# A change to a kernel

A Trainium2 kernel in raw Bass. Each change is traced through the code before it is run; then its result is given, and at the end why.

## The inputs

From the reference program:

~~~python
kernel_name = 'mk_vit_tower_d2_tok_img1024_r4_d17c4e'
~~~

The reference program's inputs, by name, type and shape:

~~~text
x: float32 [16, 3, 96, 96]
L0_tok_W: float32 [256, 768]
L0_tok_b: float32 [256]
L0_tok_cls_token: float32 [1, 1, 256]
L0_tok_pos_embed: float32 [1, 37, 256]
L0_attn_W_kv: float32 [256, 64]
L0_attn_g_kv: float32 [64]
L0_attn_W_kdec: float32 [64, 256]
L0_attn_W_vdec: float32 [64, 256]
L0_attn_W_q: float32 [256, 128]
L0_attn_W_qdec: float32 [128, 256]
L0_attn_W_krope: float32 [256, 512]
L0_attn_W_qrope: float32 [128, 512]
L0_attn_W_o: float32 [256, 256]
L0_ffn_shared_up: float32 [1, 256, 1024]
L0_ffn_shared_down: float32 [1, 1024, 256]
L0_ffn_routed_up: float32 [8, 256, 1024]
L0_ffn_routed_down: float32 [8, 1024, 256]
L0_ffn_router_w: float32 [256, 8]
L1_attn_w_in: float32 [256, 256]
L1_attn_w_x: float32 [256, 96]
L1_attn_w_dt: float32 [64, 256]
L1_attn_b_dt: float32 [256]
L1_attn_A_log: float32 [256, 16]
L1_attn_Dp: float32 [256]
L1_ffn_gate_weight: float32 [64, 256]
L1_ffn_e_bias: float32 [64]
L1_ffn_w1: float32 [64, 128, 256]
L1_ffn_w2: float32 [64, 256, 128]
L1_ffn_w3: float32 [64, 128, 256]
L1_ffn_shared_gate: float32 [256, 256]
L1_ffn_shared_up: float32 [256, 256]
L1_ffn_shared_down: float32 [256, 256]
~~~

## The kernel

This version passes the check below. Parts that the changes do not touch are left out, as marked.

~~~python
from contextlib import ExitStack
import numpy as np
import concourse.bass as bass
from concourse import mybir
F32 = mybir.dt.float32
BF16 = mybir.dt.bfloat16
ALU = mybir.AluOpType
ACT = mybir.ActivationFunctionType
AX = mybir.AxisListType
P = 128
B = 16
T = 37
NT = B * T
NTILE = -(-NT // P)
ROWS = [min(P, NT - P * t) for t in range(NTILE)]
NPAD = NTILE * P
HALF = NT // 2
D = 256
KP = 768 // P
LN_EPS = 1e-5
RMS_EPS = 1e-6
NH, HD, RD = 16, 16, 32
R_KV, R_Q = 64, 128
SCALE = float(HD + RD) ** -0.5
IMGS = 3
GR = IMGS * T
GROUPS = [(g * GR, min(GR, NT - g * GR)) for g in range(-(-NT // GR))]
NG = len(GROUPS)
MASKED = -1e30
SCR_ROPE = 16 * NT + NG * NH * 32 + 4 * NT + 2 * NT + 4 * P
E0, F0 = 9, 1024
FT0 = F0 // P
K0 = 2
SLOTS0 = 2
SHARED = SLOTS0
TS = 2 * P
ITEMS0 = (K0 * NT + (E0 - 1) * (TS - 1)) // TS
CHUNKS = -(-NT // TS)
NS = 16
R_DT = 64
DT_MIN, DT_MAX = 0.001, 0.1
E1, F1 = 66, 128
NR1, NGRP, TOPG, TOPK = 64, 8, 4, 8
CAP = 256
SCALE1 = 2.5
SLOTS1 = 3
NI = 72
W1C = 2 * 2 * F1 + D
REMOVED = -3e38
def vit_tower(nc, A, out):
    ctx = ExitStack()
    with ctx:
        def sb(name, shape, dt=F32):
            return ctx.enter_context(nc.sbuf_tensor(name, shape, dt))
        def sem(name):
            return ctx.enter_context(nc.semaphore(name))
        PS = ctx.enter_context(nc.psum_tensor("PS", [P, 8, 512], F32))
# ... lines 58 to 70 left out
        before = sb("before", [P, 8, 8])
# ... lines 72 to 82 left out
        b_dt = sb("b_dt", [P, 2])
# ... lines 84 to 88 left out
        SCR = 22800
        scratch = sb("scratch", [P, SCR])
        def views(*shapes):
            at, out_ = 0, []
            for rows, shape in shapes:
                n = int(np.prod(shape))
                v = scratch[0:rows, at:at + n]
                if len(shape) > 1:
                    names = "abcd"[:len(shape)]
                    v = v.rearrange(f"p ({' '.join(names)}) -> p {' '.join(names)}",
                                    **{c: s for c, s in zip(names[1:], shape[1:])})
                out_.append(v)
                at += n
            assert at <= SCR, at
            return out_
# ... lines 104 to 127 left out
        by_expert = nc.dram_tensor("by_expert", (ITEMS0 + SLOTS0, 2, P, D), F32, kind="Internal").ap()
# ... lines 129 to 148 left out
        BA = 4
        (u, dt, dtu, spa, spb, bT, cT, dtl, inpT, rest, barA, hs, hc, du) = views(
            (P, (2, NT)), (P, (2, NT)), (P, (2, NT)), (P, (2, NT)), (P, (2, NT)),
            (NS, (NT,)), (NS, (NT,)), (R_DT, (NT,)), (NS, (NT,)), (NS, (2, NT)),
            (P, (BA, NT)), (P, (2, NT)), (P, (4, NT)), (P, (2, NT)))
        inp3 = sb("inp3", [96, NT], BF16)
        c3 = sb("c3", [96, NT], BF16)
        mid_b = sb("mid_b", [NS, NT], BF16)
# ... lines 157 to 187 left out
        dve_step = sem("dve_step")
# ... lines 189 to 218 left out
        u_mm, u_ready, dtl_mm, dtl_ready = sem("u_mm"), sem("u_ready"), sem("dtl_mm"), sem("dtl_ready")
        b_mm, b_ready, c_mm, c_ready = sem("b_mm"), sem("b_ready"), sem("c_mm"), sem("c_ready")
        dt_mm, sp_abs, sp_ln, sp_max = sem("dt_mm"), sem("sp_abs"), sem("sp_ln"), sem("sp_max")
        dt_ready, dtu_ready, a_exp, a_ready = sem("dt_ready"), sem("dtu_ready"), sem("a_exp"), sem("a_ready")
        c3_ready, inp3_ready = sem("c3_ready"), sem("inp3_ready")
        g_mm, inp_ready, ring_ready, du_ready = sem("g_mm"), sem("inp_ready"), sem("ring_ready"), sem("du_ready")
        barA_ready, ib_mm, cb_mm, scanned = sem("barA_ready"), sem("ib_mm"), sem("cb_mm"), sem("scanned")
        hc_ready, hc_used, yscan_mm = sem("hc_ready"), sem("hc_used"), sem("yscan_mm")
        r1_mm, sig_ready, chosen_ready, pos_mm = sem("r1_mm"), sem("sig_ready"), sem("chosen_ready"), sem("pos_mm")
        w1_in = [sem(f"w1_in{s}") for s in range(SLOTS1)]
        count_mm, active_ready, place_mm, onehot_ready, lists_mm, lists_ready = (
            sem(n) for n in ("count_mm", "active_ready", "place_mm", "onehot_ready", "lists_mm", "lists_ready"))
        gu_mm, silu_ready, hT_ready = sem("gu_mm"), sem("silu_ready"), sem("hT_ready")
        y1_mm, y1_taken, out_done = sem("y1_mm"), sem("y1_taken"), sem("out_done")
        block = ctx.enter_context(nc.Block())
        YG = [(0, 1), (2, 3), (4,)]
        def spread_keys(copy, g, j):
            c0, rows = GROUPS[g]
            r = slice(32 * j, 32 * j + 32)
            return copy(keys[g % 2][r, :, j, 0:rows], qk[r, 1, :, :, c0:c0 + rows].rearrange("p m a n -> p (m a) n"))
        @block.sync
        def _(sp):
            for k in range(KP):
                sp.dma_start(patches[:, k, :], A["patchesT"][k]).then_inc(patch_in[k], 16)
                sp.dma_start(wtok[:, k, :], A["W_tok"][k]).then_inc(patch_in[k], 16)
            sp.dma_start(rowsel, A["rowsel"]).then_inc(pos_in, 16)
            sp.dma_start(posb, A["posb"]).then_inc(pos_in, 16)
            sp.dma_start(ident[:, :], A["ident"]).then_inc(ident_in, 16)
            for dst, name in ((wkv[:, :, :], "wkv"), (wq[:, :, :], "wq"), (g_kv[:, :], "g_kv"),
                              (ones64[:, :], "ones64"), (wkac, "wkac"), (cosT[:, :], "cosT"),
                              (sinT[:, :], "sinT"), (wvdec[:, :], "wvdec"), (wo[:, :, :], "wo"),
                              (maskb[:, :, :], "maskb"), (identb[:, :], "identb")):
                sp.dma_start(dst, A[name]).then_inc(attn_in, 16)
            sp.wait_ge(embed_mm, NTILE)
            for dst, name in ((wqa, "wqa"), (wqb, "wqb"), (wkar, "wkar"), (wkbr, "wkbr")):
                sp.dma_start(dst, A[name]).then_inc(attn2_in, 16)
            for dst, name in ((rw0[:, :, :], "rw0"), (gw1[:, :, :], "gw1"), (e_bias[:, :], "e_bias"),
                              (before[:, :, :], "before"), (onesb[:, :], "onesb"), (upperb[:, :], "upperb"),
                              (validb[:, :], "validb"), (upto[:, :], "upto"), (place[:, :], "place"),
                              (numbers[:, :], "numbers")):
                sp.dma_start(dst, A[name]).then_inc(route_in, 16)
            for dst, name in ((w_in[:, :, :], "w_in"), (w_x[:, :, :], "w_x"), (w_dt[:, :], "w_dt"),
                              (b_dt[:, :], "b_dt"), (a_log[:, :, :], "a_log"), (d_p[:, :], "d_p"),
                              (sel[:, :, :], "sel")):
                sp.dma_start(dst, A[name]).then_inc(scan_in, 16)
            sp.dma_start(w0dn[:, SHARED], A["w0dn"][0]).then_inc(dn_in[SHARED], 16)
            sp.wait_ge(rope_mm, 8)
            sp.dma_start(w0up[:, SHARED], A["w0up"][0]).then_inc(up_in[SHARED], 16)
            for s in range(2):
                sp.dma_start(w1s[:, s, :], A["w1"][NR1 + s]).then_inc(w1_in[s], 16)
            sp.wait_ge(items_ready, 1)
            iters0 = sp.value_load(items[0:1, ITEMS0 + SLOTS0:ITEMS0 + SLOTS0 + 1], min_val=2, max_val=ITEMS0 // SLOTS0)
            for s in range(SLOTS0):
                e = sp.value_load(items[0:1, s:s + 1], min_val=1, max_val=E0 - 1)
                sp.dma_start(w0up[:, s], A["w0up"][e]).then_inc(up_in[s], 16)
                sp.dma_start(w0dn[:, s], A["w0dn"][e]).then_inc(dn_in[s], 16)
            with sp.Fori(0, iters0 - 1) as i:
                for s in range(SLOTS0):
                    e = sp.value_load(items[0:1, bass.ds(i * SLOTS0 + (SLOTS0 + s), 1)], min_val=1, max_val=E0 - 1)
                    sp.wait_ge(up_mm, i * (SLOTS0 * 4) + (FT0 + (s + 1) * 4))
                    sp.dma_start(w0up[:, s], A["w0up"][e]).then_inc(up_in[s], 16)
                    sp.wait_ge(y_mm, i * SLOTS0 + (3 + s + 1))
                    sp.dma_start(w0dn[:, s], A["w0dn"][e]).then_inc(dn_in[s], 16)
            sp.wait_ge(lists_ready, 1)
            iters = sp.value_load(lists[0:1, 2 * NI:2 * NI + 1], min_val=2, max_val=-(-NR1 // SLOTS1))
            for s in range(SLOTS1):
                if s < 2:
                    sp.wait_ge(y1_mm, 3 * (s + 1))
                e = sp.value_load(lists[0:1, s:s + 1], min_val=0, max_val=NR1 - 1)
                sp.dma_start(w1s[:, s, :], A["w1"][e]).then_inc(w1_in[s], 16)
            with sp.Fori(0, iters - 1) as i:
                for s in range(SLOTS1):
                    e = sp.value_load(lists[0:1, bass.ds(i * SLOTS1 + (SLOTS1 + s), 1)], min_val=0, max_val=NR1 - 1)
                    sp.wait_ge(y1_mm, i * (SLOTS1 * 3) + (6 + (s + 1) * 3))
                    sp.dma_start(w1s[:, s, :], A["w1"][e]).then_inc(w1_in[s], 16)
            for t in range(NTILE):
                sp.wait_ge(y1_taken, iters * (3 * SLOTS1) + (6 + t // 2 + 1))
                sp.dma_start(out[t * P:t * P + ROWS[t], :], h[0:ROWS[t], t, :]).then_inc(out_done, 16)
            sp.wait_ge(out_done, 16 * NTILE)
        @block.gpsimd
        def _(pool):
            nc.gpsimd.memset(vpad[:, :, :, HD:32], 0.0).then_inc(v_ones, 1)
            nc.gpsimd.memset(zeros[:, :], 0.0).then_inc(zeros_ready, 1)
            pool.wait_ge(embed_mm, NTILE)
            nc.gpsimd.memset(keys[0], 0.0)
            for idx in range(8):
                which, m = idx // 4, idx % 4
                pool.wait_ge(rope_read, idx + 1)
                r = rt[:, idx % 2]
                nc.gpsimd.tensor_tensor(qk[:, which, m, 0, :], r[:, 0, :], r[:, 1, :], ALU.subtract)
                nc.gpsimd.tensor_tensor(qk[:, which, m, 1, :], r[:, 2, :], r[:, 3, :], ALU.add).then_inc(rope_done, 1)
            pool.wait_ge(rope_mm, 8)
            pool.wait_ge(kvn_ready, 1)
            nc.gpsimd.memset(keys[1], 0.0).then_inc(keys_zero, 1)
            pool.wait_ge(keys_zero, 1)
            pool.wait_ge(zeros_ready, 1)
            rows_by_expert = by_expert.rearrange("i j p d -> (i j p) d")
            part = (ITEMS0 + SLOTS0) * TS // SLOTS0
# ... lines 317 to 319 left out
            for u in range(2 * NG):
                rows = GROUPS[u // 2][1]
                x = u % 2
                pool.wait_ge(sums_ready, u + 1)
                nc.gpsimd.tensor_tensor(prob[0:rows, u % 3, :, 0:rows], prob[0:rows, u % 3, :, 0:rows],
                                        rsum[0:rows, 8 * x:8 * x + 8].unsqueeze(2).broadcast_to([rows, 8, rows]),
                                        ALU.mult).then_inc(p_ready, 1)
            pool.wait_ge(items_ready, 1)
            iters0 = pool.value_load(items[0:1, ITEMS0 + SLOTS0:ITEMS0 + SLOTS0 + 1], min_val=2, max_val=ITEMS0 // SLOTS0)
            for s in range(SLOTS0):
                pool.wait_ge(y_out[s], 16)
            pool.wait_ge(slots_ready, 1)
            for t in range(NTILE):
                for k in range(K0):
                    nc.gpsimd.indirect_dma_start(
                        rows_by_expert, bass.IndirectOffsetOnAxis(ap=slots[0:ROWS[t], k, t:t + 1], axis=0),
                        xn[0:ROWS[t], t, :], None).then_inc(sorted_out, 16)
            pool.wait_ge(sorted_out, 16 * NTILE * K0)
            for s in range(SLOTS0):
                pool.dma_start(xe[:, s, :].rearrange("p (j d) -> p j d", j=2),
                               by_expert[s].rearrange("j p d -> p j d")).then_inc(xe_in[s], 16)
            with pool.Fori(0, iters0) as i:
                for s in range(SLOTS0):
                    pool.wait_ge(xeT_mm, i * SLOTS0 + (s + 1))
                    pool.dma_start(xe[:, s, :].rearrange("p (j d) -> p j d", j=2),
                                   by_expert[i * SLOTS0 + (SLOTS0 + s)].rearrange("j p d -> p j d")).then_inc(xe_in[s], 16)
                    pool.wait_ge(y_taken, i * SLOTS0 + (6 + s + 1))
                    pool.dma_start(by_expert[i * SLOTS0 + s].rearrange("j p d -> p j d"),
                                   ysb[:, s, :].rearrange("p (j d) -> p j d", j=2)).then_inc(y_out[s], 16)
            for s in range(SLOTS0):
                pool.wait_ge(xe_in[s], iters0 * 16 + 16)
            for s in range(SLOTS0):
                pool.wait_ge(y_out[s], iters0 * 16 + 16)
            pool.sem_inc(y_all_out, 1)
            pool.wait_ge(y_all_out, 1)
            for t in range(NTILE):
                for k in range(K0):
                    nc.gpsimd.indirect_dma_start(
                        yg[0:ROWS[t], k, t, :], None, rows_by_expert,
                        bass.IndirectOffsetOnAxis(ap=slots[0:ROWS[t], k, t:t + 1], axis=0)).then_inc(yg_in[t], 16)
        @block.scalar
        def _(act):
            steps = [0]
            def link(ins):
                steps[0] += 1
                ins.then_inc(act_step, 1)
                act.wait_ge(act_step, steps[0])
            def layernorm(l):
                act.wait_ge(var_ready, l + 1)
                nc.scalar.activation(std[:, :], mv[:, :, 1], ACT.Sqrt, bias=LN_EPS).then_inc(std_ready, 1)
                act.wait_ge(xT_mm, l + 1)
                nc.scalar.copy(xT[:, 1, :], PS[:, 2:4, :].rearrange("p b n -> p (b n)")[:, 0:NPAD]).then_inc(xT_hi, 1)
            layernorm(0)
            act.wait_ge(qc_mm, 1)
            nc.scalar.copy(qc.rearrange("p (b n) -> p b n", b=2), PS[:, 2:4, 0:HALF]).then_inc(qc_ready, 1)
            act.wait_ge(kv_ready, 1)
            nc.scalar.activation(sq, kv_sb, ACT.Square).then_inc(sq_ready, 1)
            act.wait_ge(ms_mm, 1)
            nc.scalar.activation(rms.rearrange("p (b n) -> p b n", b=2), PS[0:R_KV, 4:6, 0:HALF], ACT.Sqrt,
                                 bias=RMS_EPS).then_inc(rms_ready, 1)
            act.wait_ge(v_ones, 1)
            for i in range(NG // 2):
# ... lines 382 to 392 left out
            def keys_of(g):
                if g >= 2:
                    act.wait_ge(s_mm, 2 * g - 2)
                spread_keys(nc.scalar.copy, g, 0)
                spread_keys(nc.scalar.copy, g, 1).then_inc(keys_act, 1)
            def exps(u):
                rows = GROUPS[u // 2][1]
                p = prob[0:rows, u % 3, :, 0:rows]
                act.wait_ge(s_shift, u + 1)
                nc.scalar.activation(p, p, ACT.Exp, scale=SCALE).then_inc(exp_ready, 1)
                if u % 2 and u // 2 + 2 < NG:
                    keys_of(u // 2 + 2)
# ... lines 405 to 429 left out
            act.wait_ge(r0_shift, 1)
            nc.scalar.activation(lg0[:, :, :], lg0[:, :, :], ACT.Exp).then_inc(r0_exp, 1)
            for f in range(FT0):
                z = f % 2
# ... lines 434 to 445 left out
            act.wait_ge(scan_in, 7 * 16)
            nc.scalar.activation(a_neg[:, :, :], a_log[:, :, :], ACT.Exp).then_inc(a_exp, 1)
            act.wait_ge(u_mm, 1)
            for c in range(2):
                last = nc.scalar.copy(u[:, c, :].rearrange("p (b n) -> p b n", b=2), PS[:, 2 * c:2 * c + 2, 0:HALF])
            last.then_inc(u_ready, 1)
            act.wait_ge(dtl_mm, 1)
            nc.scalar.copy(dtl.rearrange("p (b n) -> p b n", b=2), PS[0:R_DT, 4:6, 0:HALF]).then_inc(dtl_ready, 1)
            act.wait_ge(b_mm, 1)
            nc.scalar.copy(bT.rearrange("p (b n) -> p b n", b=2), PS[0:NS, 6:8, 0:HALF]).then_inc(b_ready, 1)
            act.wait_ge(c_mm, 1)
            nc.scalar.copy(cT.rearrange("p (b n) -> p b n", b=2), PS[0:NS, 4:6, 0:HALF]).then_inc(c_ready, 1)
            act.wait_ge(sp_max, 1)
            link(nc.scalar.activation(spa, spb, ACT.Abs))
            link(nc.scalar.activation(spa, spa, ACT.Exp, scale=-1.0))
            nc.scalar.activation(spa, spa, ACT.Ln, bias=1.0).then_inc(sp_ln, 1)
            act.wait_ge(dt_ready, 1)
            act.wait_ge(a_ready, 1)
            act.wait_ge(ring_ready, 1)
            for n in range(NS):
                for c in range(2):
                    k = 2 * n + c
                    if k >= BA:
                        act.wait_ge(scanned, k - BA + 1)
                    nc.scalar.activation(barA[:, k % BA, :].rearrange("p (b t) -> p b t", b=B)[:, :, 1:T],
                                         dt[:, c, :].rearrange("p (b t) -> p b t", b=B)[:, :, 1:T], ACT.Exp,
                                         scale=a_neg[:, c, n:n + 1]).then_inc(barA_ready, 1)
            layernorm(3)
            act.wait_ge(r1_mm, 1)
            nc.scalar.activation(scores[:, :, :].rearrange("p t e -> p (t e)"), PS[:, 7, 0:NTILE * NR1],
                                 ACT.Sigmoid).then_inc(sig_ready, 1)
            def silu_of(x):
                for n in range(2):
                    act.wait_ge(gu_mm, x * 2 + (n + 1))
                    nc.scalar.activation(silu_g[:, n, :], PS[:, 2 * n, 0:HALF], ACT.Silu).then_inc(silu_ready, 1)
# ... lines 481 to 488 left out
        def _(dve):
            steps = [0]
            def step(ins):
                steps[0] += 1
                ins.then_inc(dve_step, 1)
            def settle():
                dve.wait_ge(dve_step, steps[0])
            def link(ins):
                step(ins)
                settle()
            def layernorm(l):
                for t in range(NTILE):
                    step(nc.vector.bn_stats(stats[:, t, :], h[:, t, :]))
                settle()
                for t in range(NTILE):
                    last = nc.vector.bn_aggr(mv[:, t, :], stats[:, t, :])
                last.then_inc(var_ready, 1)
                dve.wait_ge(std_ready, l + 1)
                link(nc.vector.reciprocal(rstd[:, :], std[:, :]))
                for t in range(NTILE):
                    nc.vector.tensor_scalar(xn[:, t, :], h[:, t, :], mv[:, t, 0:1], rstd[:, t:t + 1],
                                            ALU.subtract, ALU.mult).then_inc(xn_ready, 1)
                dve.wait_ge(xT_mm, l + 1)
                nc.vector.tensor_copy(xT[:, 0, :], PS[:, 0:2, :].rearrange("p b n -> p (b n)")[:, 0:NPAD]).then_inc(xT_lo, 1)
            def rank_of(score):
                sj = score.unsqueeze(2).broadcast_to([P, NTILE, 8, 8])
                se = score.unsqueeze(3).broadcast_to([P, NTILE, 8, 8])
                step(nc.vector.tensor_tensor(cmp_gt[:, :, :, :], sj, se, ALU.is_gt))
                link(nc.vector.tensor_tensor(cmp_eq[:, :, :, :], sj, se, ALU.is_equal))
                link(nc.vector.tensor_tensor(cmp_eq[:, :, :, :].rearrange("p t e j -> p t (e j)"),
                                             cmp_eq[:, :, :, :].rearrange("p t e j -> p t (e j)"),
                                             before[:, :, :].rearrange("p e j -> p (e j)").unsqueeze(1).broadcast_to([P, NTILE, 64]),
                                             ALU.mult))
                link(nc.vector.tensor_tensor(cmp_gt[:, :, :, :], cmp_gt[:, :, :, :], cmp_eq[:, :, :, :], ALU.add))
                link(nc.vector.tensor_reduce(rank[:, :, :], cmp_gt[:, :, :, :], AX.X, ALU.add))
# ... lines 524 to 540 left out
            def table(tab):
                return tab[:, :].unsqueeze(1).broadcast_to([P, 8, T])
# ... lines 543 to 553 left out
            def keys_of(g):
                if g >= 2:
                    dve.wait_ge(s_mm, 2 * g - 2)
                spread_keys(nc.vector.tensor_copy, g, 2)
                spread_keys(nc.vector.tensor_copy, g, 3).then_inc(keys_dve, 1)
# ... lines 559 to 562 left out
            def shift_scores(u):
# ... lines 564 to 566 left out
                S = PS[0:rows, 2 * x:2 * x + 2, 0:4 * GR].rearrange("p j (m n) -> p j m n", m=4)[:, :, :, 0:rows]
# ... lines 568 to 575 left out
            def sums(u):
                rows = GROUPS[u // 2][1]
                rs = rsum[0:rows, 8 * (u % 2):8 * (u % 2) + 8]
                dve.wait_ge(exp_ready, u + 1)
                if u >= 2:
                    dve.wait_ge(p_ready, u - 1)
                link(nc.vector.tensor_reduce(rs, prob[0:rows, u % 3, :, 0:rows], AX.X, ALU.add))
                nc.vector.reciprocal(rs, rs).then_inc(sums_ready, 1)
# ... lines 584 to 595 left out
            def over_e(v, n=8):
                return v[:, :].unsqueeze(2).broadcast_to([P, NTILE, n])
# ... lines 598 to 669 left out
            dve.wait_ge(a_exp, 1)
            nc.vector.tensor_scalar(a_neg[:, :, :], a_neg[:, :, :], -1.0, None, ALU.mult).then_inc(a_ready, 1)
            nc.vector.memset(barA.rearrange("p r (b t) -> p r b t", b=B)[:, :, :, 0:1], 0.0).then_inc(ring_ready, 1)
            def split3(parts, x):
                link(nc.vector.tensor_copy(parts[0:NS, :], x))
                link(nc.vector.tensor_tensor(rest[:, 0, :], x, parts[0:NS, :], ALU.subtract))
                link(nc.vector.tensor_copy(parts[32:32 + NS, :], rest[:, 0, :]))
                link(nc.vector.tensor_copy(mid_b[:, :], rest[:, 0, :]))
                link(nc.vector.tensor_tensor(rest[:, 1, :], rest[:, 0, :], mid_b[:, :], ALU.subtract))
                return nc.vector.tensor_copy(parts[64:64 + NS, :], rest[:, 1, :])
            dve.wait_ge(c_ready, 1)
            split3(c3, cT).then_inc(c3_ready, 1)
            dve.wait_ge(dt_mm, 1)
            for c in range(2):
                for n, bank in enumerate((2 * c, 2 * c + 1)):
                    last = nc.vector.tensor_scalar(spb[:, c, n * HALF:(n + 1) * HALF], PS[:, bank, 0:HALF],
                                                   b_dt[:, c:c + 1], None, ALU.add)
            last.then_inc(sp_max, 1)
            dve.wait_ge(sp_max, 1)
            dve.wait_ge(sp_ln, 1)
            link(nc.vector.tensor_scalar(spb, spb, 0.0, None, ALU.max))
            link(nc.vector.tensor_tensor(spa, spa, spb, ALU.add))
            nc.vector.tensor_scalar(dt, spa, DT_MAX - DT_MIN, DT_MIN, ALU.mult, ALU.add).then_inc(dt_ready, 1)
            dve.wait_ge(dt_ready, 1)
            dve.wait_ge(u_ready, 1)
            nc.vector.tensor_tensor(dtu, dt, u, ALU.mult).then_inc(dtu_ready, 1)
            for c in range(2):
                last = nc.vector.tensor_scalar(du[:, c, :], u[:, c, :], d_p[:, c:c + 1], None, ALU.mult)
            last.then_inc(du_ready, 1)
            dve.wait_ge(g_mm, 1)
            dve.wait_ge(b_ready, 1)
            nc.vector.tensor_tensor(inpT.rearrange("p (b n) -> p b n", b=2), PS[0:NS, 6:8, 0:HALF],
                                    bT.rearrange("p (b n) -> p b n", b=2), ALU.mult).then_inc(inp_ready, 1)
            dve.wait_ge(inp_ready, 1)
            split3(inp3, inpT).then_inc(inp3_ready, 1)
            IB = PS[:, 3:5, :].rearrange("p b n -> p (b n)")[:, 0:NT]
            CB = PS[:, 5:7, :].rearrange("p b n -> p (b n)")[:, 0:NT]
            for n in range(NS):
                dve.wait_ge(ib_mm, n + 1)
                for c in range(2):
                    k = 2 * n + c
                    dve.wait_ge(barA_ready, k + 1)
                    if k >= 2:
                        dve.wait_ge(hc_ready, k - 1)
                    nc.vector.tensor_tensor_scan(hs[:, c, :], barA[:, k % BA, :], IB, 0.0, ALU.mult, ALU.add).then_inc(scanned, 1)
                dve.wait_ge(cb_mm, n + 1)
                for c in range(2):
                    k = 2 * n + c
                    dve.wait_ge(scanned, k + 1)
                    if k >= 4:
                        dve.wait_ge(hc_used, k - 3)
                    nc.vector.tensor_tensor(hc[:, k % 4, :], hs[:, c, :], CB, ALU.mult).then_inc(hc_ready, 1)
            dve.wait_ge(yscan_mm, 1)
            for t in range(NTILE):
                step(nc.vector.tensor_tensor(h[0:ROWS[t], t, :], PS[0:ROWS[t], t // 2, (t % 2) * D:(t % 2 + 1) * D],
                                             h[0:ROWS[t], t, :], ALU.add))
            settle()
            layernorm(3)
            def hidden(x):
                for n in range(2):
                    dve.wait_ge(silu_ready, x * 2 + (n + 1))
                    nc.vector.tensor_tensor(hT1[:, n * HALF:(n + 1) * HALF], silu_g[:, n, :], PS[:, 2 * n + 1, 0:HALF],
                                            ALU.mult).then_inc(hT_ready, 1)
            def add_output(x, gate):
                for grp, tiles in enumerate(YG):
                    dve.wait_ge(y1_mm, x * 3 + (grp + 1))
                    dve.wait_ge(y1_taken, x * 3 + (grp + 1))
                    for t in tiles:
                        y = PS[0:ROWS[t], 4 + grp, (t % 2) * D:(t % 2 + 1) * D]
                        if gate is None:
                            last = nc.vector.tensor_tensor(h[0:ROWS[t], t, :], y, h[0:ROWS[t], t, :], ALU.add)
                        else:
                            last = nc.vector.scalar_tensor_tensor(h[0:ROWS[t], t, :], y, gate(t), h[0:ROWS[t], t, :],
                                                                  ALU.mult, ALU.add)
                    last.then_inc(y1_taken, 1)
# ... lines 745 to 750 left out
            for t in range(NTILE):
                for g in range(NGRP):
                    step(nc.vector.max(top8g[:, t * NGRP + g, :], sfc[:, t, 8 * g:8 * g + 8]))
            hidden(0)
            settle()
            link(nc.vector.tensor_tensor(gscore[:, :, :].rearrange("p t g -> p (t g)"), top8g[:, :, 0], top8g[:, :, 1], ALU.add))
            rank_of(gscore[:, :, :])
            link(nc.vector.tensor_scalar(gscore[:, :, :], rank[:, :, :], float(TOPG), None, ALU.is_lt))
            link(nc.vector.tensor_tensor(tmp[:, :, :].rearrange("p t (g e) -> p (t g) e", g=NGRP),
                                         sfc[:, :, :].rearrange("p t (g e) -> p (t g) e", g=NGRP),
                                         gscore[:, :, :].rearrange("p t g -> p (t g)").unsqueeze(2).broadcast_to([P, NTILE * NGRP, 8]),
# ... lines 762 to 773 left out
            step(nc.vector.tensor_scalar(active[:, :], PS[0:NR1, 6, 256:257], 0.0, None, ALU.is_gt))
            nc.vector.tensor_scalar(activeb[:, :], PS[0:NR1, 6, 256:257], 0.0, None, ALU.is_gt).then_inc(active_ready, 1)
            dve.wait_ge(place_mm, 1)
            link(nc.vector.tensor_copy(upto_n[:, :], PS[0:NR1, 6, 256:257]))
            nc.vector.tensor_scalar(onehot[:, :], place[:, :], upto_n[:, 0:1], active[:, 0:1], ALU.is_equal,
                                    ALU.mult).then_inc(onehot_ready, 1)
            link(nc.vector.tensor_tensor(scores[:, :, :], scores[:, :, :], chosen[:, :, :], ALU.mult))
            link(nc.vector.tensor_reduce(r5[:, :], scores[:, :, :], AX.X, ALU.add))
# ... lines 782 to 804 left out
        def _(pe):
            mm = nc.tensor.matmul
            def transpose_xn(l):
                if l == 0:
                    pe.wait_ge(ident_in, 16)
                for t in range(NTILE):
                    pe.wait_ge(xn_ready, NTILE * l + t + 1)
                    for c in range(2):
                        last = nc.tensor.transpose(PS[:, 2 * c + t // 4, (t % 4) * P:(t % 4 + 1) * P],
                                                   xn[:, t, c * P:(c + 1) * P], ident[:, :])
                last.then_inc(xT_mm, 1)
                pe.wait_ge(xT_lo, l + 1)
                pe.wait_ge(xT_hi, l + 1)
            def half(n):
                return slice(n * HALF, (n + 1) * HALF)
# ... lines 820 to 840 left out
            pe.wait_ge(qc_ready, 1)
            pe.wait_ge(attn2_in, 4 * 16)
            for idx in range(8):
                which, m, b0 = idx // 4, idx % 4, 4 * (idx % 2)
                if idx == 1:
                    pe.wait_ge(rms_ready, 1)
                if idx >= 2:
                    pe.wait_ge(rope_read, idx - 1)
                if idx == 4:
                    pe.wait_ge(kvn_ready, 1)
                for n in range(2):
                    if which == 0:
# ... lines 853 to 868 left out
            def scores_of(u):
# ... lines 870 to 876 left out
                for m in (2 * x, 2 * x + 1):
                    S = PS[0:rows, m, 0:4 * GR].rearrange("p (j n) -> p j n", j=4)[:, :, 0:rows]
# ... lines 879 to 882 left out
            def transpose_p(u):
                rows = GROUPS[u // 2][1]
                pe.wait_ge(p_ready, u + 1)
                for q in range(2):
                    k = 2 * u + q
                    if k >= 3:
                        pe.wait_ge(pt_ready, k - 2)
                    for y in range(4):
                        last = nc.tensor.transpose(PS[0:rows, 4 + k % 3, y * GR:y * GR + rows], prob[0:rows, u % 3, 4 * q + y, 0:rows],
                                                   ident[0:rows, 0:rows])
                    last.then_inc(pt_mm, 1)
            def times_v(u):
                g, x = divmod(u, 2)
                rows = GROUPS[g][1]
                if x == 0 and g:
                    pe.wait_ge(o_ready, g)
                pe.wait_ge(pt_ready, 2 * u + 2)
                for y in range(8):
                    m, j = 2 * x + y // 4, y % 4
                    last = mm(PS[32 * j:32 * j + 32, 7, m * GR:m * GR + rows], vpad[0:rows, g, 8 * x + y, :],
                              probT[0:rows, x, y, 0:rows], start=True, stop=True)
                last.then_inc(pv_mm, 1)
# ... lines 905 to 950 left out
            def transpose_item(s):
                for j in range(2):
                    for c in range(2):
                        last = nc.tensor.transpose(PS[:, 7, c * TS + j * P:c * TS + (j + 1) * P],
                                                   xe[:, s, j * D + c * P:j * D + (c + 1) * P], ident[:, :])
                last.then_inc(xeT_mm, 1)
# ... lines 957 to 988 left out
            pe.wait_ge(u_ready, 1)
            def project(bank, rows, w, done):
                for n in range(2):
                    for k in range(2):
                        last = mm(PS[0:rows, bank + n, 0:HALF], w_x[:, k, w:w + rows], u[:, k, half(n)], start=k == 0, stop=k == 1)
                last.then_inc(done, 1)
            project(4, R_DT, 0, dtl_mm)
            project(6, NS, R_DT, b_mm)
            pe.wait_ge(dtl_ready, 1)
            for c in range(2):
                for n in range(2):
                    last = mm(PS[:, 2 * c + n, 0:HALF], w_dt[:, c * P:(c + 1) * P], dtl[:, half(n)], start=True, stop=True)
            last.then_inc(dt_mm, 1)
            project(4, NS, R_DT + NS, c_mm)
            pe.wait_ge(b_ready, 1)
            pe.wait_ge(a_ready, 1)
            pe.wait_ge(dtu_ready, 1)
            for n in range(2):
                for k in range(2):
                    last = mm(PS[0:NS, 6 + n, 0:HALF], a_neg[:, k, :], dtu[:, k, half(n)], start=k == 0, stop=k == 1)
            last.then_inc(g_mm, 1)
            for bank in range(3):
                mm(PS[:, bank, :], zerosb[:, 0:P], zerosb[:, :], start=True, stop=False, skip_group_check=True)
            pe.wait_ge(du_ready, 1)
            def add_to_y(src, c):
                for t in range(NTILE):
                    last = mm(PS[0:ROWS[t], t // 2, (t % 2) * D + c * P:(t % 2) * D + (c + 1) * P],
                              src[:, t * P:t * P + ROWS[t]], ident[:, :], start=False, stop=False, skip_group_check=True)
                return last
            def broadcast(bank, row, n, done):
                mm(PS[:, bank, 0:512], sel[:, n, :], row[:, 0:512], start=True, stop=True)
                mm(PS[:, bank + 1, 0:NT - 512], sel[:, n, :], row[:, 512:NT], start=True, stop=True).then_inc(done, 1)
            for c in range(2):
                add_to_y(du[:, c, :], c)
            pe.wait_ge(c3_ready, 1)
            pe.wait_ge(inp3_ready, 1)
            for n in range(NS):
                if n:
                    pe.wait_ge(scanned, 2 * n)
                broadcast(3, inp3, n, ib_mm)
                if n:
                    pe.wait_ge(hc_ready, 2 * n)
                broadcast(5, c3, n, cb_mm)
                if n:
                    for c in range(2):
                        add_to_y(hc[:, (2 * (n - 1) + c) % 4, :], c).then_inc(hc_used, 1)
            pe.wait_ge(hc_ready, 2 * NS)
            for c in range(2):
                add_to_y(hc[:, (2 * (NS - 1) + c) % 4, :], c)
            for bank in range(3):
# ... lines 1039 to 1045 left out
            def expert_up(s, x):
                for n in range(2):
                    for j in range(2):
                        for c in range(2):
                            w = (2 * j + c) * F1
                            last = mm(PS[:, 2 * n + j, 0:HALF], w1s[:, s, w:w + F1], xT[:, c, half(n)], start=c == 0, stop=c == 1)
                    last.then_inc(gu_mm, 1)
            def expert_down(s, x):
                for grp, tiles in enumerate(YG):
                    pe.wait_ge(hT_ready, x * 2 + (1 if grp == 0 else 2))
                    pe.wait_ge(y1_taken, x * 3 + (grp + 1))
                    for t in tiles:
                        last = mm(PS[0:ROWS[t], 4 + grp, (t % 2) * D:(t % 2 + 1) * D],
                                  hT1[:, t * P:t * P + ROWS[t]], w1s[:, s, 4 * F1:4 * F1 + D], start=True, stop=True)
                    last.then_inc(y1_mm, 1)
            for x in range(2):
                pe.wait_ge(w1_in[x], 16)
                expert_up(x, x)
                expert_down(x, x)
# ... lines 1065 to 1082 left out
            iters = pe.value_load(lists[0:1, 2 * NI:2 * NI + 1], min_val=2, max_val=-(-NR1 // SLOTS1))
            with pe.Fori(0, iters) as i:
                for s in range(SLOTS1):
                    pe.wait_ge(w1_in[s], i * 16 + (32 if s < 2 else 16))
                    expert_up(s, None)
                    expert_down(s, i * SLOTS1 + (2 + s))
SCHEDULE = []
# ... lines 1090 to 1113 left out
    before = np.broadcast_to(np.tril(np.ones((8, 8), f), -1), (P, 8, 8))
# ... lines 1115 to 1124 left out
def rows_first(w, k=P):
    return w.reshape(w.shape[0] // k, k, w.shape[1]).transpose(1, 0, 2)
def head_quads(w, width, parts):
    o = np.zeros((w.shape[0], 4, 4, 32), w.dtype)
    w4 = w.reshape(w.shape[0], 4, 4, width)
    for (a, b), at in parts:
        o[:, :, :, at:at + b - a] = w4[:, :, :, a:b]
    return o.reshape(w.shape[0], 4, 128)
def kernel(**inputs):
    import concourse.bacc as bacc
    from concourse.bass_utils import run_bass_kernel_spmd
    I = {k: np.asarray(v) for k, v in inputs.items()}
# ... lines 1137 to 1176 left out
    def gated(w):
        return w.transpose(0, 2, 1).reshape(E1, 2, P, F1).transpose(0, 2, 1, 3).reshape(E1, P, 2 * F1)
# ... lines 1179 to 1182 left out
    for name, v in a.items():
        v = np.ascontiguousarray(v)
        arrays[f"in_{name}"] = v
        aps[name] = nc.dram_tensor(f"in_{name}", v.shape, mybir.dt.from_np(v.dtype), kind="ExternalInput").ap()
    out = nc.dram_tensor("out_0", (NT, D), F32, kind="ExternalOutput").ap()
# ... lines 1188 to 1191 left out
~~~

## The check

Each version is built for the chip and then run in the instruction-level simulator with its race detector on. The run must end, and the outputs must be finite and agree with the reference within bounds. A version can fail by a data race, a semaphore race, a deadlock, NaN or inf, wrong values, a read of memory that it has not written, or a refusal by the build. The simulator fills memory that was never written with NaN and refuses most reads of bytes that still belong to an earlier tile.

## Change 1, to the kernel above

~~~diff
--- before.py
+++ after.py
@@ -28,6 +28,7 @@
 NG = len(GROUPS)
 MASKED = -1e30
 SCR_ROPE = 16 * NT + NG * NH * 32 + 4 * NT + 2 * NT + 4 * P
+SCR_CB = (10 + 1 + 1 + 1 + 1 + 2 + 4 + 4 + 4 + 2) * NT
 E0, F0 = 9, 1024
 FT0 = F0 // P
 K0 = 2
@@ -43,7 +44,7 @@
 NR1, NGRP, TOPG, TOPK = 64, 8, 4, 8
 CAP = 256
 SCALE1 = 2.5
-SLOTS1 = 3
+SLOTS1 = 2
 NI = 72
 W1C = 2 * 2 * F1 + D
 REMOVED = -3e38
@@ -150,7 +151,8 @@
         (u, dt, dtu, spa, spb, bT, cT, dtl, inpT, rest, barA, hs, hc, du) = views(
             (P, (2, NT)), (P, (2, NT)), (P, (2, NT)), (P, (2, NT)), (P, (2, NT)),
             (NS, (NT,)), (NS, (NT,)), (R_DT, (NT,)), (NS, (NT,)), (NS, (2, NT)),
-            (P, (BA, NT)), (P, (2, NT)), (P, (4, NT)), (P, (2, NT)))
+            (P, (BA, NT)), (P, (2, 2, NT)), (P, (4, NT)), (P, (2, NT)))
+        cb_sb = scratch[:, SCR_CB:SCR_CB + 2 * NT].rearrange("p (b n) -> p b n", b=2)
         inp3 = sb("inp3", [96, NT], BF16)
         c3 = sb("c3", [96, NT], BF16)
         mid_b = sb("mid_b", [NS, NT], BF16)
@@ -219,10 +221,12 @@
         u_mm, u_ready, dtl_mm, dtl_ready = sem("u_mm"), sem("u_ready"), sem("dtl_mm"), sem("dtl_ready")
         b_mm, b_ready, c_mm, c_ready = sem("b_mm"), sem("b_ready"), sem("c_mm"), sem("c_ready")
         dt_mm, sp_abs, sp_ln, sp_max = sem("dt_mm"), sem("sp_abs"), sem("sp_ln"), sem("sp_max")
+        spexp_ready = sem("spexp_ready")
         dt_ready, dtu_ready, a_exp, a_ready = sem("dt_ready"), sem("dtu_ready"), sem("a_exp"), sem("a_ready")
         c3_ready, inp3_ready = sem("c3_ready"), sem("inp3_ready")
         g_mm, inp_ready, ring_ready, du_ready = sem("g_mm"), sem("inp_ready"), sem("ring_ready"), sem("du_ready")
         barA_ready, ib_mm, cb_mm, scanned = sem("barA_ready"), sem("ib_mm"), sem("cb_mm"), sem("scanned")
+        cb_ready, hcp_ready = sem("cb_ready"), sem("hcp_ready")
         hc_ready, hc_used, yscan_mm = sem("hc_ready"), sem("hc_used"), sem("yscan_mm")
         r1_mm, sig_ready, chosen_ready, pos_mm = sem("r1_mm"), sem("sig_ready"), sem("chosen_ready"), sem("pos_mm")
         w1_in = [sem(f"w1_in{s}") for s in range(SLOTS1)]
@@ -282,8 +286,7 @@
             sp.wait_ge(lists_ready, 1)
             iters = sp.value_load(lists[0:1, 2 * NI:2 * NI + 1], min_val=2, max_val=-(-NR1 // SLOTS1))
             for s in range(SLOTS1):
-                if s < 2:
-                    sp.wait_ge(y1_mm, 3 * (s + 1))
+                sp.wait_ge(y1_mm, 3 * (s + 1))
                 e = sp.value_load(lists[0:1, s:s + 1], min_val=0, max_val=NR1 - 1)
                 sp.dma_start(w1s[:, s, :], A["w1"][e]).then_inc(w1_in[s], 16)
             with sp.Fori(0, iters - 1) as i:
@@ -302,7 +305,7 @@
             pool.wait_ge(embed_mm, NTILE)
             nc.gpsimd.memset(keys[0], 0.0)
             for idx in range(8):
-                which, m = idx // 4, idx % 4
+                m, which = divmod(idx, 2)
                 pool.wait_ge(rope_read, idx + 1)
                 r = rt[:, idx % 2]
                 nc.gpsimd.tensor_tensor(qk[:, which, m, 0, :], r[:, 0, :], r[:, 1, :], ALU.subtract)
@@ -357,6 +360,13 @@
                     nc.gpsimd.indirect_dma_start(
                         yg[0:ROWS[t], k, t, :], None, rows_by_expert,
                         bass.IndirectOffsetOnAxis(ap=slots[0:ROWS[t], k, t:t + 1], axis=0)).then_inc(yg_in[t], 16)
+            for n in range(NS):
+                pool.wait_ge(cb_ready, n + 1)
+                pool.wait_ge(scanned, 2 * n + 2)
+                if n >= 2:
+                    pool.wait_ge(hc_used, 2 * (n - 2) + 2)
+                nc.gpsimd.tensor_tensor(hc[:, (2 * n + 1) % 4, :], hs[:, n % 2, 1, :], cb_sb[:, n % 2, :],
+                                        ALU.mult).then_inc(hcp_ready, 1)
         @block.scalar
         def _(act):
             steps = [0]
@@ -451,15 +461,20 @@
             last.then_inc(u_ready, 1)
             act.wait_ge(dtl_mm, 1)
             nc.scalar.copy(dtl.rearrange("p (b n) -> p b n", b=2), PS[0:R_DT, 4:6, 0:HALF]).then_inc(dtl_ready, 1)
+            act.wait_ge(dt_mm, 1)
+            for c in range(2):
+                nc.scalar.activation(spa[:, c, :].rearrange("p (b n) -> p b n", b=2), PS[:, 2 * c:2 * c + 2, 0:HALF], ACT.Abs,
+                                     bias=b_dt[:, c:c + 1]).then_inc(sp_abs, 1)
+            for c in range(2):
+                act.wait_ge(sp_abs, c + 1)
+                nc.scalar.activation(spa[:, c, :], spa[:, c, :], ACT.Exp, scale=-1.0).then_inc(spexp_ready, 1)
             act.wait_ge(b_mm, 1)
             nc.scalar.copy(bT.rearrange("p (b n) -> p b n", b=2), PS[0:NS, 6:8, 0:HALF]).then_inc(b_ready, 1)
             act.wait_ge(c_mm, 1)
             nc.scalar.copy(cT.rearrange("p (b n) -> p b n", b=2), PS[0:NS, 4:6, 0:HALF]).then_inc(c_ready, 1)
-            act.wait_ge(sp_max, 1)
-            link(nc.scalar.activation(spa, spb, ACT.Abs))
-            link(nc.scalar.activation(spa, spa, ACT.Exp, scale=-1.0))
-            nc.scalar.activation(spa, spa, ACT.Ln, bias=1.0).then_inc(sp_ln, 1)
-            act.wait_ge(dt_ready, 1)
+            act.wait_ge(spexp_ready, 2)
+            for c in range(2):
+                nc.scalar.activation(spa[:, c, :], spa[:, c, :], ACT.Ln, bias=1.0).then_inc(sp_ln, 1)
             act.wait_ge(a_ready, 1)
             act.wait_ge(ring_ready, 1)
             for n in range(NS):
@@ -467,9 +482,15 @@
                     k = 2 * n + c
                     if k >= BA:
                         act.wait_ge(scanned, k - BA + 1)
+                    if n == 0:
+                        act.wait_ge(dt_ready, c + 1)
                     nc.scalar.activation(barA[:, k % BA, :].rearrange("p (b t) -> p b t", b=B)[:, :, 1:T],
                                          dt[:, c, :].rearrange("p (b t) -> p b t", b=B)[:, :, 1:T], ACT.Exp,
                                          scale=a_neg[:, c, n:n + 1]).then_inc(barA_ready, 1)
+                act.wait_ge(cb_mm, n + 1)
+                if n >= 2:
+                    act.wait_ge(hcp_ready, n - 1)
+                nc.scalar.copy(cb_sb[:, n % 2, :], PS[:, 5:7, :].rearrange("p b n -> p (b n)")[:, 0:NT]).then_inc(cb_ready, 1)
             layernorm(3)
             act.wait_ge(r1_mm, 1)
             nc.scalar.activation(scores[:, :, :].rearrange("p t e -> p (t e)"), PS[:, 7, 0:NTILE * NR1],
@@ -673,29 +694,29 @@
             def split3(parts, x):
                 link(nc.vector.tensor_copy(parts[0:NS, :], x))
                 link(nc.vector.tensor_tensor(rest[:, 0, :], x, parts[0:NS, :], ALU.subtract))
-                link(nc.vector.tensor_copy(parts[32:32 + NS, :], rest[:, 0, :]))
+                step(nc.vector.tensor_copy(parts[32:32 + NS, :], rest[:, 0, :]))
                 link(nc.vector.tensor_copy(mid_b[:, :], rest[:, 0, :]))
                 link(nc.vector.tensor_tensor(rest[:, 1, :], rest[:, 0, :], mid_b[:, :], ALU.subtract))
                 return nc.vector.tensor_copy(parts[64:64 + NS, :], rest[:, 1, :])
-            dve.wait_ge(c_ready, 1)
-            split3(c3, cT).then_inc(c3_ready, 1)
             dve.wait_ge(dt_mm, 1)
             for c in range(2):
-                for n, bank in enumerate((2 * c, 2 * c + 1)):
-                    last = nc.vector.tensor_scalar(spb[:, c, n * HALF:(n + 1) * HALF], PS[:, bank, 0:HALF],
-                                                   b_dt[:, c:c + 1], None, ALU.add)
-            last.then_inc(sp_max, 1)
-            dve.wait_ge(sp_max, 1)
-            dve.wait_ge(sp_ln, 1)
-            link(nc.vector.tensor_scalar(spb, spb, 0.0, None, ALU.max))
-            link(nc.vector.tensor_tensor(spa, spa, spb, ALU.add))
-            nc.vector.tensor_scalar(dt, spa, DT_MAX - DT_MIN, DT_MIN, ALU.mult, ALU.add).then_inc(dt_ready, 1)
-            dve.wait_ge(dt_ready, 1)
+                step(nc.vector.tensor_scalar(spb[:, c, :].rearrange("p (b n) -> p b n", b=2), PS[:, 2 * c:2 * c + 2, 0:HALF],
+                                             b_dt[:, c:c + 1], 0.0, ALU.add, ALU.max))
+            settle()
+            nc.vector.tensor_scalar(spb, spb, DT_MAX - DT_MIN, DT_MIN, ALU.mult, ALU.add).then_inc(sp_max, 1)
             dve.wait_ge(u_ready, 1)
-            nc.vector.tensor_tensor(dtu, dt, u, ALU.mult).then_inc(dtu_ready, 1)
             for c in range(2):
                 last = nc.vector.tensor_scalar(du[:, c, :], u[:, c, :], d_p[:, c:c + 1], None, ALU.mult)
             last.then_inc(du_ready, 1)
+            dve.wait_ge(c_ready, 1)
+            split3(c3, cT).then_inc(c3_ready, 1)
+            dve.wait_ge(sp_max, 1)
+            for c in range(2):
+                dve.wait_ge(sp_ln, c + 1)
+                nc.vector.scalar_tensor_tensor(dt[:, c, :], spa[:, c, :], DT_MAX - DT_MIN, spb[:, c, :], ALU.mult,
+                                               ALU.add).then_inc(dt_ready, 1)
+                dve.wait_ge(dt_ready, c + 1)
+                nc.vector.tensor_tensor(dtu[:, c, :], dt[:, c, :], u[:, c, :], ALU.mult).then_inc(dtu_ready, 1)
             dve.wait_ge(g_mm, 1)
             dve.wait_ge(b_ready, 1)
             nc.vector.tensor_tensor(inpT.rearrange("p (b n) -> p b n", b=2), PS[0:NS, 6:8, 0:HALF],
@@ -709,16 +730,14 @@
                 for c in range(2):
                     k = 2 * n + c
                     dve.wait_ge(barA_ready, k + 1)
-                    if k >= 2:
-                        dve.wait_ge(hc_ready, k - 1)
-                    nc.vector.tensor_tensor_scan(hs[:, c, :], barA[:, k % BA, :], IB, 0.0, ALU.mult, ALU.add).then_inc(scanned, 1)
+                    if n >= 2:
+                        dve.wait_ge((hc_ready, hcp_ready)[c], n - 1)
+                    nc.vector.tensor_tensor_scan(hs[:, n % 2, c, :], barA[:, k % BA, :], IB, 0.0, ALU.mult, ALU.add).then_inc(scanned, 1)
                 dve.wait_ge(cb_mm, n + 1)
-                for c in range(2):
-                    k = 2 * n + c
-                    dve.wait_ge(scanned, k + 1)
-                    if k >= 4:
-                        dve.wait_ge(hc_used, k - 3)
-                    nc.vector.tensor_tensor(hc[:, k % 4, :], hs[:, c, :], CB, ALU.mult).then_inc(hc_ready, 1)
+                dve.wait_ge(scanned, 2 * n + 1)
+                if n >= 2:
+                    dve.wait_ge(hc_used, 2 * (n - 2) + 1)
+                nc.vector.tensor_tensor(hc[:, (2 * n) % 4, :], hs[:, n % 2, 0, :], CB, ALU.mult).then_inc(hc_ready, 1)
             dve.wait_ge(yscan_mm, 1)
             for t in range(NTILE):
                 step(nc.vector.tensor_tensor(h[0:ROWS[t], t, :], PS[0:ROWS[t], t // 2, (t % 2) * D:(t % 2 + 1) * D],
@@ -751,10 +770,10 @@
             for t in range(NTILE):
                 for g in range(NGRP):
                     step(nc.vector.max(top8g[:, t * NGRP + g, :], sfc[:, t, 8 * g:8 * g + 8]))
-            hidden(0)
             settle()
             link(nc.vector.tensor_tensor(gscore[:, :, :].rearrange("p t g -> p (t g)"), top8g[:, :, 0], top8g[:, :, 1], ALU.add))
             rank_of(gscore[:, :, :])
+            hidden(0)
             link(nc.vector.tensor_scalar(gscore[:, :, :], rank[:, :, :], float(TOPG), None, ALU.is_lt))
             link(nc.vector.tensor_tensor(tmp[:, :, :].rearrange("p t (g e) -> p (t g) e", g=NGRP),
                                          sfc[:, :, :].rearrange("p t (g e) -> p (t g) e", g=NGRP),
@@ -841,12 +860,13 @@
             pe.wait_ge(qc_ready, 1)
             pe.wait_ge(attn2_in, 4 * 16)
             for idx in range(8):
-                which, m, b0 = idx // 4, idx % 4, 4 * (idx % 2)
+                m, which = divmod(idx, 2)
+                b0 = 4 * which
                 if idx == 1:
                     pe.wait_ge(rms_ready, 1)
                 if idx >= 2:
                     pe.wait_ge(rope_read, idx - 1)
-                if idx == 4:
+                if idx == 1:
                     pe.wait_ge(kvn_ready, 1)
                 for n in range(2):
                     if which == 0:
@@ -993,18 +1013,18 @@
                         last = mm(PS[0:rows, bank + n, 0:HALF], w_x[:, k, w:w + rows], u[:, k, half(n)], start=k == 0, stop=k == 1)
                 last.then_inc(done, 1)
             project(4, R_DT, 0, dtl_mm)
-            project(6, NS, R_DT, b_mm)
             pe.wait_ge(dtl_ready, 1)
             for c in range(2):
                 for n in range(2):
                     last = mm(PS[:, 2 * c + n, 0:HALF], w_dt[:, c * P:(c + 1) * P], dtl[:, half(n)], start=True, stop=True)
             last.then_inc(dt_mm, 1)
+            project(6, NS, R_DT, b_mm)
             project(4, NS, R_DT + NS, c_mm)
             pe.wait_ge(b_ready, 1)
             pe.wait_ge(a_ready, 1)
-            pe.wait_ge(dtu_ready, 1)
-            for n in range(2):
-                for k in range(2):
+            for k in range(2):
+                pe.wait_ge(dtu_ready, k + 1)
+                for n in range(2):
                     last = mm(PS[0:NS, 6 + n, 0:HALF], a_neg[:, k, :], dtu[:, k, half(n)], start=k == 0, stop=k == 1)
             last.then_inc(g_mm, 1)
             for bank in range(3):
@@ -1027,12 +1047,15 @@
                     pe.wait_ge(scanned, 2 * n)
                 broadcast(3, inp3, n, ib_mm)
                 if n:
-                    pe.wait_ge(hc_ready, 2 * n)
+                    pe.wait_ge(hc_ready, n)
+                    pe.wait_ge(cb_ready, n)
                 broadcast(5, c3, n, cb_mm)
                 if n:
+                    pe.wait_ge(hcp_ready, n)
                     for c in range(2):
                         add_to_y(hc[:, (2 * (n - 1) + c) % 4, :], c).then_inc(hc_used, 1)
-            pe.wait_ge(hc_ready, 2 * NS)
+            pe.wait_ge(hc_ready, NS)
+            pe.wait_ge(hcp_ready, NS)
             for c in range(2):
                 add_to_y(hc[:, (2 * (NS - 1) + c) % 4, :], c)
             for bank in range(3):
@@ -1083,7 +1106,7 @@
             iters = pe.value_load(lists[0:1, 2 * NI:2 * NI + 1], min_val=2, max_val=-(-NR1 // SLOTS1))
             with pe.Fori(0, iters) as i:
                 for s in range(SLOTS1):
-                    pe.wait_ge(w1_in[s], i * 16 + (32 if s < 2 else 16))
+                    pe.wait_ge(w1_in[s], i * 16 + 32)
                     expert_up(s, None)
                     expert_down(s, i * SLOTS1 + (2 + s))
 SCHEDULE = []
~~~

### Trace

**Step 1. Hunks in order.**
- `SCR_CB` is a new offset: 30·NT columns of `scratch`.
- `SLOTS1` goes from 3 to 2, touching the `w1s` slots, `w1_in`, `iters` and the loops over routed experts.
- `hs` becomes (2, 2, NT), which moves `hc` and `du`. `cb_sb` holds two rows of NT at `SCR_CB`.
- New semaphores are `spexp_ready`, `cb_ready` and `hcp_ready`. `sp_abs` comes into use.
- The sync queue loses `if s < 2`.
- Pool's rope decode becomes `m, which = divmod(idx, 2)`.
- Pool gains a loop writing the odd `hc` slots.
- Scalar takes Abs from PSUM banks 0–3 and splits Exp and Ln by c. It also copies banks 5–6 into `cb_sb`.
- Vector reorders softplus, `du` and `split3`. It scans into `hs[:, n % 2, c]` and makes only even `hc` slots.
- `hidden(0)` moves after `rank_of`.
- TensorE gets the rope order, the kvn wait at idx 1, the projection order, the g loop by k, the new hc waits and `i * 16 + 32`.

**Step 2. Scratch.** NT is 592. The views take 10 + 4·1 + 2 + 4 + 4 + 4 + 2 = 30 rows of NT, or 17760 columns. `SCR_CB` sums to the same 30, so `cb_sb` spans 17760 to 18944, below `SCR = 22800`, and overlaps none of these views. The 4-D view `hs` uses names a, b, c on the free side, which `views` supports. Other views of `scratch` above 16576 are defined in lines left out. Scan writes above 16576 begin only after the u projection.

**Step 3. `SLOTS1 = 2`.** Shared experts x = 0, 1 use slots 0 and 1 at `w1_in` = 16. Sync reloads slot s after `y1_mm` reaches 3 or 6, exactly when the shared expert in it has finished. TensorE then waits for 32 at i = 0. In the loop, the refill of slot s on trip i waits for 6i + 6 + 3(s+1). Item 2i+s is expert 2 + 2i + s, whose last group gives 3(2 + 2i + s + 1), the same number. The refill brings `w1_in` to 48 for i = 1, which is 16 + 32. The last trip refills nothing and `Fori(0, iters - 1)` agrees. `max_val` is 32; 64 items fit in NI = 72. The line forming `iters` on chip is left out.

**Step 4. Rope order.** `b0 = 4 * which` equals the old `4 * (idx % 2)`, so banks and `rt` slots by idx are unchanged. TensorE and Pool decode idx alike, so q and k land in the right `qk` rows. idx 1 is now a key product and waits for both `rms_ready` and `kvn_ready`. Could this wait form a cycle? Only if the vector queue forms kvn after consuming rope idx 1 or later. Those lines are left out, and the diff does not alter them. This stays a residual risk.

**Step 5. Softplus values.** Vector forms max(x + b, 0), settles, then scales by 0.099 and adds 0.001 into `spb`, giving `sp_max`. Scalar forms |x + b|, exp(−·) and ln(1 + ·) in `spa`. Then `dt = spa * 0.099 + spb`, the same function as before. Exp c waits `sp_abs` c+1; Ln waits `spexp_ready` 2; vector waits `sp_ln` c+1. All increments of each semaphore come from one in-order engine. `b_dt` is loaded: scalar has passed `scan_in, 7 * 16`.

**Step 6. Banks 0–3.** `w_dt` products overwrite the banks `u` came from only after `u_ready`. The zeroing of banks 0–2 comes after `dtu_ready` 2. That implies `sp_ln` 2, hence both Abs reads, and the settled vector reads. PE writes are therefore ordered after both readers.

Scalar and vector, however, both read banks 0–3 after `dt_mm` alone. The Trainium skill's PSUM page counts two engines reading one bank and quadrant at once as a collision on the chip. Nothing orders the two read streams. No bytes change between them, so no data hazard exists in the ordinary sense; whether the check flags read against read is not shown.

**Step 7. Projections and g.** dtl in banks 4–5 is read before `w_dt`, by `dtl_ready`; then b goes to 6–7 and c to 4–5. Scalar follows the same order, dt_mm, b_mm, c_mm, so no cycle forms. g in banks 6–7 waits `b_ready`. Its loop opens bank 6 and bank 7 with k = 0, then adds k = 1 to each. The groups are in different banks, so neither start clears the other's bits. `last` is k = 1, n = 1, and matmuls complete in program order, so `g_mm` covers both.

**Step 8. `split3`.** The copy to `parts[32:48]` is now a step, and the following link settles both counts. Both read `rest[:, 0]` and write different tensors. `rest[:, 1]` is written only after that settle.

**Step 9. Scan, trips 0 to 2.** Trip 0: vector waits `ib_mm` 1, scans into hs slot 0, c = 0 and 1. After `cb_mm` 1 and `scanned` 1 it writes hc slot 0. Scalar copies CB into `cb_sb` slot 0; Pool waits `cb_ready` 1 and `scanned` 2 and writes hc slot 1. All Pool operands are SBUF, legal for that engine.

Trip 1 on TensorE: `scanned` 2, then IB; `hc_ready` 1 and `cb_ready` 1, so both readers of banks 5–6 are finished before CB is rewritten; `hcp_ready` 1, then both adds, `hc_used` = 2.

Trip 2: vector reuses hs slot 0 after `hc_ready` 1 and `hcp_ready` 1, the two readers of trip 0. hc slot 0 waits `hc_used` 1, slot 1 waits 2. Scalar reuses `cb_sb` slot 0 after `hcp_ready` 1.

**Step 10. Trip 15 and cycles.** Scalar's `barA` k = 30 waits `scanned` 27 and k = 31 waits 28, both from trip 13. They are issued before it waits `cb_mm` 16. TensorE's CB 15 needs trip 14's hc and copy, and neither waits on trip 15. The tail waits `hc_ready` 16 and `hcp_ready` 16 before the last adds. Counts close without a cycle. `barA` at n = 0 waits `dt_ready` c+1, so dt is written first.

**Step 11. CB readers.** Scalar's copy and vector's multiply both read banks 5–6 after `cb_mm` n+1. This is the same read–read pattern as in step 6, on every trip. The writers before and after are ordered by `cb_mm` and by `hc_ready` with `cb_ready`.

**Step 12. `hidden(0)`.** It waits only `silu_ready`; silu needs only `gu_mm`. `rank_of` ends in a link, and the `is_lt` after `hidden(0)` reads settled `rank`. TensorE's `expert_down(0)` merely waits longer.

**Step 13. Weighing.** The printed counts, slots and arithmetic agree. Remaining doubts are the unordered reads of shared PSUM banks by two engines, and the kvn wait at idx 1 against vector lines left out. The riskiest new access is Pool's read of `hs` and `cb_sb`, closed by `pool.wait_ge(scanned, 2 * n + 2)` and `pool.wait_ge(cb_ready, n + 1)`. The forecast is a pass, with a bank conflict as the likeliest alternative.

Verdict before the run: it passes the check (chance of passing: 71 in 100).

### Result

The version failed with a data race.

~~~text
PsumBankConflict: PSUM bank conflict (core 0): Activation READ(PS) and the earlier DVE READ(PS) both use PSUM bank 0, partitions 0-31, and nothing orders them: the earlier instruction is DVE instruction #270 and engine Activation is only synchronized with DVE instructions through #267.
Prior Instruction I-1442 : DVE TensorScalarPtr wait:S[dt_mm]>=1 out=[dt.float32@scratch_set+4736:[[22800, 128], [1, 592]]] in=[dt.float32@PS_set:[[4096, 128], [512, 2], [1, 296]], dt.float32@b_dt_set:[[2, 128], [1, 1]], 0] op0=AluOpType.add reverse0=False op1=AluOpType.max reverse1=False apply_transpose=False is_tensor_scalar_addr=False is_scalar_tensor_tensor=False is_tensor_tensor_scan=False negate_second_output=False  update:S[dve_step]++1
Current Instruction I-799 : ACT Activation wait:S[dt_mm]>=1 out=[dt.float32@scratch_set+3552:[[22800, 128], [1, 592]]] in=[dt.float32@PS_set:[[4096, 128], [512, 2], [1, 296]], dt.float32@b_dt_set:[[2, 128], [1, 1]], 1, 0] func=ActivationFunctionType.Abs  update:S[sp_abs]++1
~~~

## Trying a fix

Step 6 found this: DVE's read for `spb` (#270) and Activation's Abs share bank 0 after `dt_mm`, while Activation knows DVE only through #267. Step 11's reads of banks 5-6 after `cb_mm` repeat it. A repair can order each pair; DVE can wait for `sp_abs` and `cb_ready`.

~~~diff
--- before.py
+++ after.py
@@ -701,4 +701,5 @@
             dve.wait_ge(dt_mm, 1)
             for c in range(2):
+                dve.wait_ge(sp_abs, c + 1)
                 step(nc.vector.tensor_scalar(spb[:, c, :].rearrange("p (b n) -> p b n", b=2), PS[:, 2 * c:2 * c + 2, 0:HALF],
                                              b_dt[:, c:c + 1], 0.0, ALU.add, ALU.max))
@@ -735,4 +736,5 @@
                     nc.vector.tensor_tensor_scan(hs[:, n % 2, c, :], barA[:, k % BA, :], IB, 0.0, ALU.mult, ALU.add).then_inc(scanned, 1)
                 dve.wait_ge(cb_mm, n + 1)
+                dve.wait_ge(cb_ready, n + 1)
                 dve.wait_ge(scanned, 2 * n + 1)
                 if n >= 2:
~~~

Each vector read now starts after Abs c has left its two banks, and each `CB` multiply after that trip's copy. Neither wait closes a cycle: Abs needs only earlier products, and copy n needs this trip's `cb_mm` and, from trip 2, `hcp_ready` n - 1, all fed by earlier trips. The counts match one increment per c and per trip. What remains is a hidden fault in left-out users of `scratch` beyond column 16576, or in the routed experts. A pass is likelier. Chance of passing: 82 in 100.

The patched version passed the check.

The run confirms that the two waits clear the reported conflict and close no cycle; the patched version was not run on a chip. The patch cures the fault: each vector read now follows the scalar read of the same banks. It gives up the overlap of those reads and keeps the rest of the change. The wait for `cb_ready` was not tested alone, so its need is not proven by a run.

## Why change 1 failed

The rule that decides: two engines' accesses to one PSUM bank and quadrant with nothing ordering them are reported as a bank conflict, reads included; by the Trainium skill's PSUM page, two engines that access one bank and quadrant at the same time collide on the chip, reads included. Before the change Scalar waited for `sp_max` and read `spb` in SBUF, and Vector alone read `CB`, so one engine read each of these regions. On a chip the fault appears when the two reads meet in one bank and quadrant at the same time: that page measured the error for this pairing, and colliding readers mostly got wrong data.

The trace in hindsight. Step 6 found the exact pair, "Scalar and vector, however, both read banks 0–3 after `dt_mm` alone", then set it aside with "no data hazard exists in the ordinary sense; whether the check flags read against read is not shown". The first half misled: the PSUM page says that colliding readers mostly get wrong data. The second half gave no ground to leave the pair unordered, and the run reported it as a data race.

Step 11 found the same pattern on banks 5-6 and left it there. Step 13 named a bank conflict as the likeliest alternative, yet it treated pairs known to be unordered as a doubt and called Pool's SBUF read the riskiest access.

Step 4's doubt about the kvn wait at idx 1 did not come true in the simulator: the patched version keeps that wait and passes. The recounted numbers in steps 2, 3, 9 and 10 hold.

To carry over. When a change gives a second engine its own access to a PSUM bank and quadrant that another engine already reads or writes, look for waits that order the two accesses, two reads included; a shared wait on the matmul's semaphore orders neither read against the other.
